# A change to a kernel

A Trainium2 kernel in raw Bass. Each change is traced through the code before it is run; then its result is given, and at the end why.

## The inputs

The reference program's inputs, by name, type and shape:

~~~text
x: float32 [8, 56, 256]
ctx_1024: float32 [8, 1500, 128]
mask_BxS2_bf1: bool [8, 1500]
L0_attn_w_qkv: float32 [768, 256]
L0_attn_w_proj: float32 [256, 256]
L0_attn_b_proj: float32 [256]
L0_xattn_Wq: float32 [256, 2048]
L0_xattn_Wk: float32 [128, 1024]
L0_xattn_Wv: float32 [128, 1024]
L0_xattn_Wo: float32 [2048, 256]
L0_ffn_gate_w: float32 [256, 64]
L0_ffn_bias: float32 [64]
L0_ffn_w_gate: float32 [64, 256, 96]
L0_ffn_w_up: float32 [64, 256, 96]
L0_ffn_w_down: float32 [64, 96, 256]
L0_ffn_ws_gate: float32 [256, 96]
L0_ffn_ws_up: float32 [256, 96]
L0_ffn_ws_down: float32 [96, 256]
~~~

## The kernel

This version passes the check below. Parts that the changes do not touch are left out, as marked.

~~~python
from contextlib import ExitStack
import concourse.bass as bass
from concourse import mybir
F32 = mybir.dt.float32
F16 = mybir.dt.float16
BF16 = mybir.dt.bfloat16
U8 = mybir.dt.uint8
I32 = mybir.dt.int32
ALU = mybir.AluOpType
ACT = mybir.ActivationFunctionType
AX = mybir.AxisListType
P = 128
B, N, C = 8, 56, 256
NT = B // 2
HALF = 64
CC = C // P
# ... lines 17 to 20 left out
SK, D = 1500, 128
KT, KP = 12, 125
QH, GH = 16, 8
NQ = N * QH
QT = NQ // P
NB = 3
KB = SK // NB
TB = KT // NB
PAIR = 2 * QT
TILES = B * QT
E, TOPK, G, KG, F = 64, 6, 8, 4, 96
EG = E // G
CAP = 48
SLOT = 64
GE = 8
NG = E // GE
GP = GE // 2
PAIRS = E // 2
SCALE = 2.5
LN_EPS, DEN_EPS = 1e-5, 1e-15
BIG = 1e30
LOG_P = 6.931471805599453
# ... lines 43 to 59 stand in the diff
        return self.by[f] in (engine, "b")
def decoder_kernel(nc, x, ctx, mask, w_qkv, w_proj, b_proj, Wq, Wk, Wv, Wo, gate_w, bias,
                   w_gate, w_up, w_down, ws_gate, ws_up, ws_down, out):
    with ExitStack() as stack:
        def sb(name, shape, dt):
            return stack.enter_context(nc.sbuf_tensor(name, shape, dt))
        def sem(name):
            return stack.enter_context(nc.semaphore(name))
        def carver(region):
            at = [0]
# ... lines 70 to 85 left out
        cut = carver(ra)
# ... lines 87 to 89 left out
        wqkv_in = cut([6, C], F32, 4)
        wqkvT = cut([CC, 3 * C], F32, 4)
# ... lines 92 to 96 left out
        cut = carver(ra)
# ... lines 98 to 102 left out
        cut = carver(rb)
# ... lines 104 to 108 left out
        aoT = cut([CC, NT * P], F32, 4)
        cut = carver(rb)
        cT = cut([2, 2, SK], F16, 2)
# ... lines 112 to 114 left out
        cut = carver(rc)
        Qt = cut([2, B, NQ], F16, 2)
        cut = carver(rc)
        x2h = cut([2, NT, CC, P], F16, 2)
        disp = cut([2, NT, GE, SLOT], F16, 2)
        xs = cut([2, CC, GE, SLOT], F32, 4)
        dispT = cut([GP, NT * P], F16, 2)
        w_grp = cut([2, NT, GE, 2], F16, 2)
# ... lines 123 to 125 left out
        c16 = sb("c16", [KP, 2, KT, 2, D], F16)
        m_in = sb("m_in", [P, SK], U8)
        mb = sb("mb", [P, 2, SK], BF16)
        W2 = sb("W2", [P, 2, QH, C], F16)
        x_sb = sb("x_sb", [P, NT, C], F32)
        xT = sb("xT", [P, CC, NT * P], F32)
        x1 = sb("x1", [P, NT, C], F32)
        x1T = sb("x1T", [P, CC, NT * P], F32)
        x1T16 = x1T[:].bitcast(F16).rearrange("p s (a t) -> p s a t", a=CC)
        wp_in = sb("wp_in", [P, CC, C], F32)
        wpT = sb("wpT", [P, CC, C], F32)
        bproj = sb("bproj", [P, C], F32)
        ident = sb("ident", [P, P], F32)
        ident16 = sb("ident16", [P, P], F16)
        ones16 = sb("ones16", [P, P], F16)
        before = sb("before", [P, P], F16)
# ... lines 142 to 144 left out
        slots = sb("slots", [P, CAP], F16)
        in_batch = sb("in_batch", [P, 2], F32)
        valid = sb("valid", [P, 1], F32)
# ... lines 148 to 154 left out
        warm = sb("warm", [P, 1], F32)
        on = sb("on", [P, 2, D], F32)
# ... lines 157 to 165 left out
        wsd = sb("wsd", [F, C], F32)
        cut = carver(rb)
        r1 = cut([NT, E], F32, 4)
        r2 = cut([NT, E], F32, 4)
# ... lines 170 to 172 left out
        gs = cut([NT, G + KG], F32, 4)
        gsr = cut([NT, G + KG], F32, 4)
        t8 = cut([NT, 8], F32, 4)
        t6 = cut([NT, 8], F32, 4)
        gsel = cut([NT, G], F32, 4)
        gpen = cut([NT, G], F32, 4)
        sel16 = cut([NT, E], F16, 2)
        w16 = cut([NT, E + GE, 2], F16, 2)
# ... lines 181 to 187 stand in the diff
        h_sb = cut([2, F], F32, 4)
# ... lines 189 to 196 stand in the diff
        ctx_dma, mask_dma = sem("ctx_dma"), sem("mask_dma")
        ew_dma = [sem("ew_dma0"), sem("ew_dma1")]
        out_dma = sem("out_dma")
        pads_zero = sem("pads_zero")
        const_step = sem("const_step")
        consts_set = sem("consts_set")
        dve_const = sem("dve_const")
        filled, emptied_v, emptied_a = sem("filled"), sem("emptied_v"), sem("emptied_a")
        filled2, emptied2_v, emptied2_a = sem("filled2"), sem("emptied2_v"), sem("emptied2_a")
# ... lines 206 to 208 left out
        ao_ready = sem("ao_ready")
        ctx_high = sem("ctx_high")
        ctx_split, mask_bias, q_staged, oT_zero = sem("ctx_split"), sem("mask_bias"), sem("q_staged"), sem("oT_zero")
        scored, p_trans, pv_done, o_trans, cT_trans, proj_done = (
            sem(n) for n in ("scored", "p_trans", "pv_done", "o_trans", "cT_trans", "proj_done"))
        masked, row_max, bias_ready, p_low, recip1, recip_ready, o_norm, pair_sum = (
# ... lines 215 to 223 stand in the diff
        y_filled, y_copied, y_copied_a, yb_filled = sem("y_filled"), sem("y_copied"), sem("y_copied_a"), sem("yb_filled")
        front, mid = Fills(FRONT), Fills(MID)
        def front_wait(eng, name, i=0):
            f = front.at(name, i)
            if front.takes("v", f):
                eng.wait_ge(emptied_v, front.emptied("v", f))
            if front.takes("a", f):
                eng.wait_ge(emptied_a, front.emptied("a", f))
        def mid_wait(eng, name, i=0):
            f = mid.at(name, i)
            if mid.takes("v", f):
                eng.wait_ge(emptied2_v, mid.emptied("v", f))
            if mid.takes("a", f):
                eng.wait_ge(emptied2_a, mid.emptied("a", f))
        def wait_alone(eng, semaphore, value):
            value = value if isinstance(value, int) else eng.to_reg(value)
            eng.wait_ge(consts_set, 8)
            eng.wait_ge(semaphore, value)
# ... lines 242 to 248 stand in the diff
                             x.rearrange("(j k) n c -> k n j c", k=2)[k]).then_inc(x_in, 16)
            sp.dma_start(wp_in[:], w_proj.rearrange("(g p) c -> p g c", p=P)).then_inc(wp_dma, 16)
            sp.dma_start(wk_in, Wk.rearrange("e (g d) -> e g d", d=D)).then_inc(wk_dma, 16)
            sp.dma_start(wq_in, Wq.rearrange("(k p) n -> p k n", p=P)).then_inc(wq_dma, 16)
            sp.dma_start(bproj[:], b_proj.rearrange("(a c) -> a c", a=1).to_broadcast([P, C])).then_inc(bproj_dma, 16)
            sp.dma_start(wv_in, Wv.rearrange("e (g d) -> e g d", d=D)).then_inc(wv_dma, 16)
# ... lines 255 to 289 left out
        def _(pool):
            steps = [0]
            def chained(ins):
                steps[0] += 1
                ins.then_inc(const_step, 1)
                pool.wait_ge(const_step, steps[0])
# ... lines 296 to 342 left out
            pool.wait_ge(pv_done, PAIR * (NT - 1) + QT)
            split_ctx(B, 0)
            pool.wait_ge(pair_sum, NT)
# ... lines 346 to 351 stand in the diff
            def fill(name, i=0):
                f = front.at(name, i)
                if f >= 8:
                    g = f - 8
                    if front.takes("v", g):
                        pe.wait_ge(emptied_v, front.emptied("v", g))
# ... lines 358 to 366 stand in the diff
                                               wqkv_in[:, 3 * half + g, P * c:P * (c + 1)], ident[:])
                last.then_inc(filled, 1)
            pe.wait_ge(x_in, 32)
# ... lines 370 to 435 left out
            for i in range(8):
# ... lines 437 to 441 left out
                last.then_inc(filled, 1)
            pe.wait_ge(ao_ready, 1)
            for c in range(CC):
                o = fill("aoT", c)
# ... lines 446 to 482 stand in the diff
            front_wait(pe, "x1T", 1)
            for h in range(QH):
                o = fill("Qt", h)
                for n, (c, mh, xh) in enumerate([(c, mh, xh) for c in range(CC) for mh, xh in ((0, 0), (0, 1), (1, 0))]):
                    last = nc.tensor.matmul(o[:, 0:B * N], M[:, mh, h, c, :],
# ... lines 488 to 503 stand in the diff
                pe.wait_ge(o_norm, o_read)
                if not (isinstance(i, int) and i == 0):
                    pe.wait_ge(pair_sum, i)
                for h in range(QH):
# ... lines 508 to 513 left out
            def tile_step(i, j, first=False, parts="STPOC"):
                n = PAIR * i + j
                b, par = 2 * i + j // QT, (j // QT) % 2
                cols = slice(P * (j % QT), P * (j % QT + 1))
# ... lines 518 to 608 left out
            last.then_inc(filled2, 1)
            for j in range(NT):
                o = fill2("shgu", j)
                for c in range(CC):
                    last = nc.tensor.matmul(o[:, 0:2 * F], x1T[:, c, P * j:P * (j + 1)], wsgu[:, c, :, :],
# ... lines 614 to 628 stand in the diff
                for k in range(j + 1):
# ... lines 630 to 655 stand in the diff
                    for j in range(NT):
                        last = nc.tensor.matmul(misc2[:, C + 4 * q:C + 4 * (q + 1)],
                                                disp[:, par, j, 2 * q:2 * q + 2, :].rearrange("p e s -> p (e s)"),
# ... lines 659 to 673 stand in the diff
                        pe.wait_ge(dT_copied, n)
                    o = dT_bank.bitcast(F16)[:, 512 * (q % 2):512 * (q % 2 + 1)]
                    for j in range(NT):
                        last = nc.tensor.transpose(o[:, P * j:P * (j + 1)],
                                                   disp[:, par, j, 2 * gq:2 * gq + 2, :].rearrange("p e s -> p (e s)"),
# ... lines 679 to 686 stand in the diff
                    for c in range(CC):
                        for s in range(2):
                            e = 2 * gq + s
                            last = nc.tensor.matmul(gu_bank[SLOT * s:SLOT * (s + 1), q % 2, 0:2 * F],
# ... lines 691 to 704 stand in the diff
                    pe.wait_ge(hT_copied, n)
                    if not (first and q < 2):
                        pe.wait_ge(o_high, n - 1)
                        pe.wait_ge(o_low, n - 1)
                    dq, dp = (q - 1) % GP, ((q - 1) // GP) % 2
                    for s in range(2):
                        last = nc.tensor.matmul(dn_bank[SLOT * s:SLOT * (s + 1), 0:C],
# ... lines 712 to 724 stand in the diff
                pair_step(0, q, first=True)
            with pe.Fori(1, NG // 2) as i:
                for q in range(2 * GP):
                    pair_step(i, q)
# ... lines 729 to 741 left out
        def _(act):
            def take(name, i=0):
                f = front.at(name, i)
# ... lines 745 to 756 stand in the diff
            for c in mine("qT"):
                nc.scalar.activation(qT[:, c, :], take("qT", c), ACT.Relu).then_inc(emptied_a, 1)
            for j in mine("kv"):
                nc.scalar.copy(v_aug[:, j, :, 0:HD],
                               take("kv", j)[:, C:2 * C].rearrange("p (h d) -> p h d", d=HD)).then_inc(emptied_a, 1)
            nc.scalar.copy(wpT[:].rearrange("p a b -> p (a b)"), take("wpT")).then_inc(emptied_a, 1)
# ... lines 763 to 765 left out
            for i in mine("WqT"):
                nc.scalar.copy(wqT[:, 2 * i:2 * i + 2].rearrange("p a b c -> p (a b c)"),
                               take("WqT", i)).then_inc(emptied_a, 1)
            for i in mine("M"):
                nc.scalar.mul(M[:, 0, 2 * i:2 * i + 2].rearrange("p a b c -> p (a b c)"), take("M", i),
                              M_UP * D ** -0.5).then_inc(emptied_a, 1)
            for c in mine("aoT"):
                nc.scalar.copy(aoT[:, c, :], take("aoT", c)).then_inc(emptied_a, 1)
# ... lines 774 to 796 stand in the diff
                b = 2 * i + j // QT
                u = j % QT - (QT - NB)
                if "C" in parts and u >= 0:
                    act.wait_ge(cT_trans, NB * b + u + 1)
                    copy_cT((j // QT + 1) % 2, u, misc.bitcast(F16)).then_inc(cT_copied, 1)
# ... lines 802 to 843 left out
            def take2(name, i=0):
                f = mid.at(name, i)
                act.wait_ge(filled2, f + 1)
                return ps[:, f % 8, :]
            nc.scalar.copy(x1T[:, 1, :], take2("x2T", 1)).then_inc(emptied2_a, 1)
# ... lines 849 to 863 stand in the diff
                    if not (first and q < 2):
# ... lines 865 to 870 stand in the diff
                    act.wait_ge(w_copied, g1 + 1)
                    if not (first and q < 3):
# ... lines 873 to 884 stand in the diff
                for q in range(2 * GP):
                    pair_step(i, q)
            pair_step(NG // 2, 0, parts="N")
            act.wait_ge(y_filled, 2)
            nc.scalar.copy(yT_sb[:, 0, :], ps[:, 0, :]).then_inc(y_copied_a, 1)
            std(4)
        @block.vector
        def _(dve):
            steps = [0]
            def chained(ins):
                steps[0] += 1
                ins.then_inc(dve_step, 1)
                dve.wait_ge(dve_step, steps[0])
            def take(name, i=0):
                f = front.at(name, i)
# ... lines 900 to 906 stand in the diff
                    last = nc.vector.bn_stats(st[:, j, :], src[:, j, :])
                chained(last)
                for j in tiles:
                    last = nc.vector.bn_aggr(mv[:, j, :], st[:, j, :])
                chained(last)
                nc.vector.tensor_scalar(ve[:, w], mv[:, w, 1], LN_EPS, None, ALU.add).then_inc(ln_var, 1)
                dve.wait_ge(ln_std, k)
                chained(nc.vector.reciprocal(rstd[:, w], sd[:, w]))
                for j in tiles:
                    nc.vector.tensor_scalar(dst[:, j, :], src[:, j, :], mv[:, j, 0:1], rstd[:, j:j + 1],
                                            ALU.subtract, ALU.mult).then_inc(ln_out, 1)
            chained(nc.vector.memset(x_sb[32:64, :, :], 0.0))
# ... lines 919 to 925 stand in the diff
            for c in mine("qT"):
                nc.vector.tensor_scalar(qT[:, c, :], take("qT", c), 0.0, None, ALU.max).then_inc(emptied_v, 1)
            dve.wait_ge(dve_const, 1)
            for j in mine("kv"):
# ... lines 930 to 956 left out
            for i in mine("M"):
                o = take("M", i)
                dve.wait_ge(emptied_a, front.emptied("a", front.at("M", i)))
                nc.vector.scalar_tensor_tensor(M[:, 1, 2 * i:2 * i + 2].rearrange("p a b c -> p (a b c)"), o,
                                               M_UP * D ** -0.5, M[:, 0, 2 * i:2 * i + 2].rearrange("p a b c -> p (a b c)"),
                                               ALU.mult, ALU.subtract).then_inc(emptied_v, 1)
            for c in mine("aoT"):
                nc.vector.tensor_copy(aoT[:, c, :], take("aoT", c)).then_inc(emptied_v, 1)
            for j in range(NT):
                last = nc.vector.tensor_tensor(x_sb[:, j, :], x_sb[:, j, :], take("proj", j)[:, 0:C], ALU.add)
# ... lines 967 to 991 stand in the diff
                b, par, tp = 2 * i + j // QT, (j // QT) % 2, j % 2
                if "S" in parts:
                    if j % QT == 0:
# ... lines 995 to 1031 left out
                if ("O" in parts or "X" in parts) and not (first and j < 3):
                    m = (j - 3) % PAIR
                    at = slice(P * (m % QT), P * (m % QT + 1))
# ... lines 1035 to 1055 left out
            def take2(name, i=0):
                f = mid.at(name, i)
                dve.wait_ge(filled2, f + 1)
                return ps[:, f % 8, :]
            nc.vector.tensor_copy(x1T[:, 0, :], take2("x2T", 0)).then_inc(emptied2_v, 1)
# ... lines 1061 to 1097 left out
            chained(last)
            chained(nc.vector.tensor_copy(t6[:, :, 0:TOPK], m8[:, NT:2 * NT, 0:TOPK]))
            for j in range(NT):
                last = nc.vector.match_replace(r4[:, j, :], t6[:, j, :], r3[:, j, :], -3 * BIG)
# ... lines 1102 to 1149 stand in the diff
                        dve.wait_ge(dn_filled, n - 2)
                    nc.vector.tensor_copy(hT[:, (q - 1) % 2, :], misc2[0:F, 0:P]).then_inc(hT_copied, 1)
                if "G" in parts:
                    dve.wait_ge(dT_filled, n + 1)
                    if not (first and q < GP):
                        dve.wait_ge(comb_done, n - GP + 1)
                    nc.vector.tensor_copy(dispT[:, q % GP, :],
                                          dT_bank.bitcast(F16)[:, 512 * (q % 2):512 * (q % 2 + 1)]).then_inc(dT_copied, 1)
                    dve.wait_ge(silu_done, n + 1)
                    if not (first and q < 2):
                        dve.wait_ge(hT_filled, n - 1)
                    nc.vector.tensor_tensor(h_sb[:, q % 2, :], act_g[:, q % 2, :],
                                            gu_bank[:, q % 2, F:2 * F], ALU.mult).then_inc(h_ready, 1)
                if "N" in parts and not (first and q < 1):
                    g1p, dq = ((q - 1) // GP) % 2, (q - 1) % GP
                    dve.wait_ge(o_high, n)
# ... lines 1166 to 1175 stand in the diff
                for q in range(2 * GP):
                    pair_step(i, q)
# ... lines 1178 to 1183 stand in the diff
                                               ps[:, 2 + j // 2, C * (j % 2):C * (j % 2 + 1)], ALU.add)
            chained(last)
            norm(x_sb, x1, 4)
_INS = ["x", "ctx_1024", "mask_BxS2_bf1", "L0_attn_w_qkv", "L0_attn_w_proj", "L0_attn_b_proj", "L0_xattn_Wq",
# ... lines 1188 to 1205 left out
~~~

## The check

Each version is built for the chip and then run in the instruction-level simulator with its race detector on. The run must end, and the outputs must be finite and agree with the reference within bounds. A version can fail by a data race, a semaphore race, a deadlock, NaN or inf, wrong values, a read of memory that it has not written, or a refusal by the build. The simulator fills memory that was never written with NaN and refuses most reads of bytes that still belong to an earlier tile.

## Change 1, to the kernel above

~~~diff
--- before.py
+++ after.py
@@ -43,17 +43,20 @@
 M_UP, W_UP = 64.0, 256.0
 FRONT = [("wqkvT", 4, "va"), ("xT", 2, "va"), ("qT", 2, "va"), ("kv", 4, "b"), ("wpT", 1, "a"),
          ("WkT", 2, "va"), ("G", 8, "v"), ("WqT", 8, "av"), ("lin", 4, "v"), ("M", 8, "b"),
-         ("aoT", 2, "va"), ("proj", 4, "v"), ("WvT", 2, "a"), ("W2", 8, "b"), ("x1T", 2, "b"),
-         ("Qt", 16, "b"), ("cT", NB, "av")]
-MID = [("x2T", 2, "va"), ("logit", 1, "a"), ("shgu", 4, "b"), ("shT", 1, "v"), ("shy", 4, "v"), ("pos", 1, "v")]
+         ("aoT", 2, "va"), ("WvT", 2, "a"), ("proj", 4, "v"), ("W2", 6, "b"), ("x1T", 2, "b"),
+         ("cT", NB, "av"), ("W2", 2, "b"), ("Qt", 16, "b")]
+MID = [("x2T", 2, "va"), ("logit", 1, "a"), ("shgu", 4, "a"), ("shT", 1, "a"), ("shy", 2, "a"), ("pos", 1, "v"),
+       ("shy", 2, "a")]
+EARLY_W2 = range(6)
+LATE_W2 = range(6, 8)
 class Fills:
     def __init__(self, plan):
-        self.first, self.by = {}, []
+        self.where, self.by = {}, []
         for name, n, engines in plan:
-            self.first[name] = len(self.by)
+            self.where.setdefault(name, []).extend(range(len(self.by), len(self.by) + n))
             self.by += [engines[i % len(engines)] for i in range(n)]
     def at(self, name, i=0):
-        return self.first[name] + i
+        return self.where[name][i]
     def emptied(self, engine, f):
         return sum(e in (engine, "b") for e in self.by[:f + 1])
     def takes(self, engine, f):
@@ -181,7 +184,8 @@
         posm = cut([NT, E + GE], F16, 2)
         wsum = cut([NT], F32, 4)
         wrec = cut([NT], F32, 4)
-        sh_g = cut([2, F], F32, 4)
+        sh_g = cut([NT, F], F32, 4)
+        sh_u = cut([NT, F], F32, 4)
         sh_h = cut([NT, F], F32, 4)
         sh_hT = cut([NT * P], F32, 4)[0:F]
         act_g = cut([2, F], F32, 4)
@@ -189,8 +193,9 @@
         hT = cut([2, P], F32, 4)[0:F]
         o_hl = cut([2, 2, C], F16, 2)
         ps = stack.enter_context(nc.psum_tensor("ps", [P, 8, 512], F32))
-        x_in, wqkv_dma, wp_dma, wk_dma, wq_dma, wv_dma, wo_dma, small_dma = (
-            sem(n) for n in ("x_in", "wqkv_dma", "wp_dma", "wk_dma", "wq_dma", "wv_dma", "wo_dma", "small_dma"))
+        x_in, wp_dma, wk_dma, wq_dma, wv_dma, wo_dma, small_dma = (
+            sem(n) for n in ("x_in", "wp_dma", "wk_dma", "wq_dma", "wv_dma", "wo_dma", "small_dma"))
+        wqkv_dma = [sem("wqkv_dma0"), sem("wqkv_dma1")]
         bproj_dma = sem("bproj_dma")
         tiles_set = sem("tiles_set")
         oT_low = sem("oT_low")
@@ -215,9 +220,9 @@
             sem(n) for n in ("masked", "row_max", "bias_ready", "p_low", "recip1", "recip_ready", "o_norm", "pair_sum"))
         exp_done, p_high, o2_done, oT_copied, cT_copied = (
             sem(n) for n in ("exp_done", "p_high", "o2_done", "oT_copied", "cT_copied"))
-        x2_split, routed, sh_act, sh_done = sem("x2_split"), sem("routed"), sem("sh_act"), sem("sh_done")
-        disp_built, xs_filled, xs_a, xs_v, w_filled, w_copied = (
-            sem(n) for n in ("disp_built", "xs_filled", "xs_a", "xs_v", "w_filled", "w_copied"))
+        x2_split, routed, sh_done, x2_summed = sem("x2_split"), sem("routed"), sem("sh_done"), sem("x2_summed")
+        disp_built, w_built, xs_filled, xs_copied, w_filled, w_copied = (
+            sem(n) for n in ("disp_built", "w_built", "xs_filled", "xs_copied", "w_filled", "w_copied"))
         dT_filled, dT_copied, gu_filled, silu_done, h_ready, hT_filled, hT_copied, dn_filled, o_high, o_low, comb_done = (
             sem(n) for n in ("dT_filled", "dT_copied", "gu_filled", "silu_done", "h_ready", "hT_filled", "hT_copied",
                              "dn_filled", "o_high", "o_low", "comb_done"))
@@ -242,7 +247,9 @@
         block = stack.enter_context(nc.Block())
         @block.sync
         def _(sp):
-            sp.dma_start(wqkv_in, w_qkv.rearrange("(g p) c -> p g c", p=P)).then_inc(wqkv_dma, 16)
+            for half in range(2):
+                sp.dma_start(wqkv_in[:, 3 * half:3 * half + 3, :],
+                             w_qkv.rearrange("(g p) c -> p g c", p=P)[:, 3 * half:3 * half + 3, :]).then_inc(wqkv_dma[half], 16)
             sp.wait_ge(pads_zero, 1)
             for k in range(2):
                 sp.dma_start(x_sb[HALF * k:HALF * k + N, :, :],
@@ -346,6 +353,25 @@
             for m, v in ((gs[:, :, G:G + KG], -2 * BIG), (t8, -2 * BIG), (t6, -2 * BIG), (r3[:, :, E:E + 2], -2 * BIG),
                          (w16[:, :, E:, :], 0.0), (posm[:, :, E:], 1000.0), (disp, 0.0), (xs, 0.0)):
                 nc.gpsimd.memset(m, v).then_inc(tiles_set, 1)
+            pool.wait_ge(emptied2_a, mid.emptied("a", mid.at("shgu", NT - 1)))
+            nc.gpsimd.tensor_tensor(sh_h[:], sh_g[:], sh_u[:], ALU.mult).then_inc(sh_done, 1)
+            def build(g, par):
+                for j in range(NT):
+                    last = nc.gpsimd.tensor_tensor(disp[:, par, j, :, 0:CAP],
+                                                   posm[:, j, bass.ds(GE * g, GE)].unsqueeze(2).to_broadcast([P, GE, CAP]),
+                                                   slots[:].unsqueeze(1).to_broadcast([P, GE, CAP]), ALU.is_equal)
+                last.then_inc(disp_built, 1)
+                nc.gpsimd.tensor_copy(w_grp[:, par], w16[:, :, bass.ds(GE * g, GE), :]).then_inc(w_built, 1)
+            pool.wait_ge(w_built, 1)
+            build(1, 1)
+            pool.wait_ge(emptied2_a, mid.emptied("a", mid.at("shy", NT - 1)))
+            nc.gpsimd.tensor_tensor(x_sb[:], x_sb[:], x1[:], ALU.add).then_inc(x2_summed, 1)
+            with pool.Fori(1, NG // 2) as i:
+                for k in range(2):
+                    wait_alone(pool, dT_filled, GP * (2 * i + k - 1))
+                    build(2 * i + k, k)
+            pool.wait_ge(dT_filled, GP * (NG - 1))
+            build(NG, 0)
         @block.tensor
         def _(pe):
             pe.wait_ge(consts_set, 8)
@@ -358,9 +384,10 @@
                     if front.takes("a", g):
                         pe.wait_ge(emptied_a, front.emptied("a", g))
                 return ps[:, f % 8, :]
-            pe.wait_ge(wqkv_dma, 16)
             for i in range(4):
-                c, half = i // 2, i % 2
+                c, half = i % 2, i // 2
+                if c == 0:
+                    pe.wait_ge(wqkv_dma[half], 16)
                 o = fill("wqkvT", i)
                 for g in range(3):
                     last = nc.tensor.transpose(o[:, P * g:P * (g + 1)],
@@ -446,37 +473,51 @@
                 for j in range(NT):
                     last = nc.tensor.transpose(o[:, P * j:P * (j + 1)], ao[:, j, P * c:P * (c + 1)], ident[:])
                 last.then_inc(filled, 1)
-            front_wait(pe, "wpT")
-            front_wait(pe, "aoT", 0)
-            front_wait(pe, "aoT", 1)
-            for j in range(NT):
-                o = fill("proj", j)
-                for c in range(CC):
-                    last = nc.tensor.matmul(o[:, 0:C], aoT[:, c, P * j:P * (j + 1)], wpT[:, c, :],
-                                            start=(c == 0), stop=(c == CC - 1))
-                last.then_inc(filled, 1)
             pe.wait_ge(wv_dma, 16)
             for i in range(2):
                 o = fill("WvT", i)
                 for g in range(4):
                     last = nc.tensor.transpose(o[:, D * g:D * (g + 1)], wv_in[:, 4 * i + g, :], ident[:])
                 last.then_inc(filled, 1)
+            front_wait(pe, "wpT")
+            front_wait(pe, "aoT", 0)
+            front_wait(pe, "aoT", 1)
+            for j in range(NT):
+                o = fill("proj", j)
+                for c in range(CC):
+                    last = nc.tensor.matmul(o[:, 0:C], aoT[:, c, P * j:P * (j + 1)], wpT[:, c, :],
+                                            start=(c == 0), stop=(c == CC - 1))
+                last.then_inc(filled, 1)
             front_wait(pe, "WvT", 0)
             front_wait(pe, "WvT", 1)
             pe.wait_ge(wo_dma, 16)
-            for i in range(8):
+            def multiply_W2(i):
                 o = fill("W2", i)
                 for n in range(2):
                     h = 2 * i + n
                     last = nc.tensor.matmul(o[:, C * n:C * (n + 1)], wvT[:, h // 2, :], wo_in[:, h, :],
                                             start=True, stop=True)
                 last.then_inc(filled, 1)
+            for i in EARLY_W2:
+                multiply_W2(i)
             pe.wait_ge(ln_out, NT)
             for c in range(CC):
                 o = fill("x1T", c)
                 for j in range(NT):
                     last = nc.tensor.transpose(o[:, P * j:P * (j + 1)], x1[:, j, P * c:P * (c + 1)], ident[:])
                 last.then_inc(filled, 1)
+            pe.wait_ge(ctx_split, 1)
+            def transpose_ctx(o, parity, u):
+                for hl in range(2):
+                    for t in range(TB):
+                        at = 512 * hl + P * t
+                        last = nc.tensor.transpose(o[:, at:at + KP], c16[:, parity, TB * u + t, hl, :],
+                                                   ident16[0:KP, 0:KP])
+                return last
+            for u in range(NB):
+                transpose_ctx(fill("cT", u).bitcast(F16), 0, u).then_inc(filled, 1)
+            for i in LATE_W2:
+                multiply_W2(i)
             front_wait(pe, "M", 6)
             front_wait(pe, "M", 7)
             front_wait(pe, "x1T", 0)
@@ -488,16 +529,6 @@
                                             x1T16[:, xh, c, :].rearrange("p (b t) -> p b t", t=HALF)[:, :, 0:N],
                                             start=(n == 0), stop=(n == 3 * CC - 1))
                 last.then_inc(filled, 1)
-            pe.wait_ge(ctx_split, 1)
-            def transpose_ctx(o, parity, u):
-                for hl in range(2):
-                    for t in range(TB):
-                        at = 512 * hl + P * t
-                        last = nc.tensor.transpose(o[:, at:at + KP], c16[:, parity, TB * u + t, hl, :],
-                                                   ident16[0:KP, 0:KP])
-                return last
-            for u in range(NB):
-                transpose_ctx(fill("cT", u).bitcast(F16), 0, u).then_inc(filled, 1)
             score, prob_t, o_bank, misc = ps[:, 0:NB], ps[:, NB:2 * NB], ps[:, 6], ps[:, 7]
             def project(i, o_read):
                 pe.wait_ge(oT_low, PAIR * (i + 1))
@@ -614,15 +645,16 @@
                                             start=(c == 0), stop=(c == CC - 1))
                 last.then_inc(filled2, 1)
             o = fill2("shT")
-            mid_wait(pe, "shgu", NT - 1)
+            pe.wait_ge(sh_done, 1)
             for j in range(NT):
                 last = nc.tensor.transpose(o[0:F, P * j:P * (j + 1)], sh_h[:, j, :], ident[:])
             last.then_inc(filled2, 1)
             mid_wait(pe, "shT")
-            for j in range(NT):
+            def shared_down(j):
                 o = fill2("shy", j)
-                last = nc.tensor.matmul(o[:, 0:C], sh_hT[:, P * j:P * (j + 1)], wsd[:], start=True, stop=True)
-                last.then_inc(filled2, 1)
+                nc.tensor.matmul(o[:, 0:C], sh_hT[:, P * j:P * (j + 1)], wsd[:], start=True, stop=True).then_inc(filled2, 1)
+            shared_down(0)
+            shared_down(1)
             pe.wait_ge(routed, 1)
             o = fill2("pos")
             for j in range(NT):
@@ -630,26 +662,31 @@
                     last = nc.tensor.matmul(o[:, E * j:E * (j + 1)], (before if k == j else ones16)[:],
                                             sel16[:, k, :], start=(k == 0), stop=(k == j))
             last.then_inc(filled2, 1)
+            shared_down(2)
+            shared_down(3)
             mid_wait(pe, "pos")
             mid_wait(pe, "shy", NT - 1)
             y_acc, xs_bank, gu_bank, misc2, dn_bank, dT_bank = ps[:, 0:2], ps[:, 2], ps[:, 3:5], ps[:, 5], ps[:, 6], ps[:, 7]
             for c in range(CC):
                 nc.tensor.matmul(y_acc[:, c, :], zero16[:, 0:P], zero16[:], start=True, stop=False,
                                  skip_group_check=True)
-            def dispatch(g, par, c, first):
-                if c == 0:
+            def dispatch(g, par, piece, first=False):
+                c, half = piece // 2, piece % 2
+                if piece == 0:
                     pe.wait_ge(disp_built, g + 1)
                     if not first:
-                        pe.wait_ge(xs_v, g)
-                else:
-                    pe.wait_ge(xs_a, g + 1)
-                for j in range(NT):
+                        pe.wait_ge(xs_copied, CC * g)
+                if piece == 2:
+                    pe.wait_ge(xs_copied, CC * g + 1)
+                for j in (2 * half, 2 * half + 1):
                     for hl in range(2):
                         last = nc.tensor.matmul(xs_bank[:, 0:GE * CAP], x2h[:, hl, j, c, :],
                                                 disp[:, par, j, :, 0:CAP], start=(j == 0 and hl == 0),
                                                 stop=(j == NT - 1 and hl == 1))
-                last.then_inc(xs_filled, 1)
+                if half == 1:
+                    last.then_inc(xs_filled, 1)
             def slot_weights(g, par, first, n):
+                pe.wait_ge(w_built, g + 1)
                 if not first:
                     pe.wait_ge(hT_copied, n)
                 for q in range(GP):
@@ -659,15 +696,15 @@
                                                 w_grp[:, par, j, 2 * q:2 * q + 2, :].rearrange("p e s -> p (e s)"),
                                                 start=(j == 0), stop=(j == NT - 1))
                 last.then_inc(w_filled, 1)
-            def pair_step(i, q, first=False, parts="DGTCN"):
+            def pair_step(i, q, first=False, parts="GTCN"):
                 n = 2 * GP * i + q
                 g, par, gq = 2 * i + q // GP, (q // GP) % 2, q % GP
                 if "T" in parts and not (first and q < 1):
                     pe.wait_ge(h_ready, n)
                     if not (first and q < 2):
                         pe.wait_ge(hT_copied, n - 1)
-                    if (q - 1) % GP == 2:
-                        pe.wait_ge(w_copied, 2 * i + (q - 1) // GP + 2)
+                    if gq == 0:
+                        pe.wait_ge(w_copied, g + 1)
                     nc.tensor.transpose(misc2[0:F, 0:P], h_sb[:, (q - 1) % 2, :], ident[:]).then_inc(hT_filled, 1)
                 if "G" in parts:
                     if not (first and q < 1):
@@ -679,8 +716,7 @@
                                                    ident16[:])
                     last.then_inc(dT_filled, 1)
                     if gq == 0:
-                        pe.wait_ge(xs_a, g + 1)
-                        pe.wait_ge(xs_v, g + 1)
+                        pe.wait_ge(xs_copied, CC * (g + 1))
                         pe.wait_ge(ew_dma[par], 48 * (i + 1))
                     if not (first and q < 2):
                         pe.wait_ge(h_ready, n - 1)
@@ -691,14 +727,15 @@
                                                     xs[:, par, c, e, :], w_gu[:, par, :, e, F * c:F * (c + 1)],
                                                     start=(c == 0), stop=(c == CC - 1))
                     last.then_inc(gu_filled, 1)
+                    dispatch(g + 1, 1 - par, gq)
                 if "C" in parts and not (first and q < 2):
                     pe.wait_ge(o_high, n - 1)
                     pe.wait_ge(o_low, n - 1)
                     pe.wait_ge(dT_copied, n - 1)
                     for c in range(CC):
                         for hl in range(2):
-                            last = nc.tensor.matmul(y_acc[:, c, :], o_hl[:, q % 2, hl, P * c:P * (c + 1)],
-                                                    dispT[:, (q - 2) % GP, :], start=False, stop=False,
+                            last = nc.tensor.matmul(batches(y_acc[:, c, :]), o_hl[:, q % 2, hl, P * c:P * (c + 1)],
+                                                    batches(dispT[:, (q - 2) % GP, :]), start=False, stop=False,
                                                     skip_group_check=True)
                     last.then_inc(comb_done, 1)
                 if "N" in parts and not (first and q < 1):
@@ -712,13 +749,12 @@
                                                 hT[:, (q - 1) % 2, SLOT * s:SLOT * (s + 1)],
                                                 w_dn[0:F, dp, 2 * dq + s, :], start=True, stop=True)
                     last.then_inc(dn_filled, 1)
-                if "D" in parts and gq == 1:
-                    dispatch(g + 1, 1 - par, 0, False)
-                if "D" in parts and gq == 2:
-                    dispatch(g + 1, 1 - par, 1, False)
+                if "G" in parts and gq == GP - 1:
                     slot_weights(g + 1, 1 - par, False, n)
-            dispatch(0, 0, 0, True)
-            dispatch(0, 0, 1, True)
+            def batches(cols):
+                return cols.rearrange("p (b t) -> p b t", t=HALF)[:, :, 0:N]
+            for piece in range(2 * CC):
+                dispatch(0, 0, piece, first=True)
             slot_weights(0, 0, True, 0)
             pe.wait_ge(w_copied, 1)
             for q in range(2 * GP):
@@ -745,12 +781,12 @@
                 act.wait_ge(filled, f + 1)
                 return ps[:, f % 8, :]
             def mine(name):
-                return [i for i in range(dict((p[0], p[1]) for p in FRONT)[name]) if front.takes("a", front.at(name, i))]
+                return [i for i, f in enumerate(front.where[name]) if front.takes("a", f)]
             def std(k, tiles=slice(0, NT)):
                 act.wait_ge(ln_var, k)
                 nc.scalar.activation(sd[:, tiles], ve[:, tiles], ACT.Sqrt).then_inc(ln_std, 1)
             for i in mine("wqkvT"):
-                nc.scalar.copy(wqkvT[:, i // 2, 384 * (i % 2):384 * (i % 2 + 1)],
+                nc.scalar.copy(wqkvT[:, i % 2, 384 * (i // 2):384 * (i // 2 + 1)],
                                take("wqkvT", i)[:, 0:384]).then_inc(emptied_a, 1)
             for c in mine("xT"):
                 nc.scalar.copy(xT[:, c, :], take("xT", c)).then_inc(emptied_a, 1)
@@ -774,23 +810,28 @@
             for i in mine("WvT"):
                 nc.scalar.copy(wvT[:, 4 * i:4 * i + 4, :].rearrange("p a b -> p (a b)"),
                                take("WvT", i)).then_inc(emptied_a, 1)
-            for i in mine("W2"):
+            def high_W2(i):
                 nc.scalar.mul(W2[:, 0, 2 * i:2 * i + 2, :].rearrange("p a b -> p (a b)"),
                               take("W2", i), W_UP).then_inc(emptied_a, 1)
-                if i == 0:
-                    std(1)
-            nc.scalar.activation(warm[:], ident[:, 0:1], ACT.Exp)
-            for c in mine("x1T"):
-                nc.scalar.copy(x1T16[:, 0, c, :], take("x1T", c)).then_inc(emptied_a, 1)
-            for h in range(QH):
-                nc.scalar.copy(Qt[:, 0].rearrange("p b (t h) -> p b t h", h=QH)[:, :, :, h],
-                               take("Qt", h)[:, 0:B * N].rearrange("p (b t) -> p b t", t=N)).then_inc(emptied_a, 1)
             def copy_cT(dst_par, u, bank16):
                 return nc.scalar.copy(
                     cT[:, dst_par, :, KB * u:KB * (u + 1)].rearrange("p s (t k) -> p s t k", k=KP),
                     bank16.rearrange("p (s t k) -> p s t k", s=2, k=P)[:, :, :, 0:KP])
+            for i in EARLY_W2:
+                high_W2(i)
+                if i == 0:
+                    std(1)
+            for c in mine("x1T"):
+                nc.scalar.copy(x1T16[:, 0, c, :], take("x1T", c)).then_inc(emptied_a, 1)
             for u in mine("cT"):
                 copy_cT(0, u, take("cT", u).bitcast(F16)).then_inc(emptied_a, 1)
+            for i in LATE_W2:
+                high_W2(i)
+            for h in range(QH):
+                nc.scalar.copy(Qt[:, 0].rearrange("p b (t h) -> p b t h", h=QH)[:, :, :, h],
+                               take("Qt", h)[:, 0:B * N].rearrange("p (b t) -> p b t", t=N)).then_inc(emptied_a, 1)
+                if h == 0:
+                    nc.scalar.activation(warm[:], ident[:, 0:1], ACT.Exp)
             prob_t, o_bank, misc = ps[:, NB:2 * NB], ps[:, 6], ps[:, 7]
             def tile_step(i, j, first=False, parts="HEOC"):
                 n = PAIR * i + j
@@ -849,15 +890,18 @@
             nc.scalar.activation(r1[:].rearrange("p a b -> p (a b)"), take2("logit")[:, 0:NT * E],
                                  ACT.Sigmoid).then_inc(emptied2_a, 1)
             for j in range(NT):
-                if j >= 2:
-                    act.wait_ge(sh_done, j - 1)
-                nc.scalar.activation(sh_g[:, j % 2, :], take2("shgu", j)[:, 0:F], ACT.Silu).then_inc(emptied2_a, 1)
+                o = take2("shgu", j)
+                nc.scalar.activation(sh_g[:, j, :], o[:, 0:F], ACT.Silu)
+                nc.scalar.copy(sh_u[:, j, :], o[:, F:2 * F]).then_inc(emptied2_a, 1)
+            nc.scalar.copy(sh_hT[:], take2("shT")[0:F, :]).then_inc(emptied2_a, 1)
+            for j in range(NT):
+                nc.scalar.copy(x_sb[:, j, :], take2("shy", j)[:, 0:C]).then_inc(emptied2_a, 1)
             gu_bank, xs_bank, dn_bank = ps[:, 3:5], ps[:, 2], ps[:, 6]
-            def move_rows(g, par):
-                act.wait_ge(xs_filled, 2 * g + 1)
-                nc.scalar.copy(xs[:, par, 0, :, 0:CAP],
-                               xs_bank[:, 0:GE * CAP].rearrange("p (e s) -> p e s", s=CAP)).then_inc(xs_a, 1)
-            def pair_step(i, q, first=False, parts="GND"):
+            def move_rows(g, par, c):
+                act.wait_ge(xs_filled, CC * g + c + 1)
+                nc.scalar.copy(xs[:, par, c, :, 0:CAP],
+                               xs_bank[:, 0:GE * CAP].rearrange("p (e s) -> p e s", s=CAP)).then_inc(xs_copied, 1)
+            def pair_step(i, q, first=False, parts="GN"):
                 n = 2 * GP * i + q
                 if "G" in parts:
                     act.wait_ge(gu_filled, n + 1)
@@ -865,6 +909,8 @@
                         act.wait_ge(h_ready, n - 1)
                     nc.scalar.activation(act_g[:, q % 2, :], gu_bank[:, q % 2, 0:F],
                                          ACT.Silu).then_inc(silu_done, 1)
+                    if q % 2 == 1:
+                        move_rows(2 * i + q // GP + 1, (q // GP + 1) % 2, q % GP // 2)
                 if "N" in parts and not (first and q < 1):
                     g1, dq = 2 * i + (q - 1) // GP, (q - 1) % GP
                     act.wait_ge(dn_filled, n)
@@ -873,12 +919,10 @@
                         act.wait_ge(comb_done, n - 2)
                     nc.scalar.activation(o_hl[:, (q - 1) % 2, 0, :], dn_bank[:, 0:C], ACT.Copy,
                                          scale=ws_slot[:, g1_par(q), dq:dq + 1]).then_inc(o_high, 1)
-                if "D" in parts and q % GP == 1:
-                    move_rows(2 * i + q // GP + 1, (q // GP + 1) % 2)
             def g1_par(q):
                 return ((q - 1) // GP) % 2
-            act.wait_ge(routed, 2)
-            move_rows(0, 0)
+            for c in range(CC):
+                move_rows(0, 0, c)
             for q in range(2 * GP):
                 pair_step(0, q, first=True)
             with act.Fori(1, NG // 2) as i:
@@ -900,7 +944,7 @@
                 dve.wait_ge(filled, f + 1)
                 return ps[:, f % 8, :]
             def mine(name):
-                return [i for i in range(dict((p[0], p[1]) for p in FRONT)[name]) if front.takes("v", front.at(name, i))]
+                return [i for i, f in enumerate(front.where[name]) if front.takes("v", f)]
             def norm(src, dst, k, tiles=range(NT)):
                 w = slice(tiles[0], tiles[-1] + 1)
                 for j in tiles:
@@ -919,7 +963,7 @@
             nc.vector.memset(x_sb[96:128, :, :], 0.0).then_inc(pads_zero, 1)
             nc.vector.memset(v_aug[:, :, :, HD:VW], 1.0).then_inc(dve_const, 1)
             for i in mine("wqkvT"):
-                nc.vector.tensor_copy(wqkvT[:, i // 2, 384 * (i % 2):384 * (i % 2 + 1)],
+                nc.vector.tensor_copy(wqkvT[:, i % 2, 384 * (i // 2):384 * (i // 2 + 1)],
                                       take("wqkvT", i)[:, 0:384]).then_inc(emptied_v, 1)
             for c in mine("xT"):
                 nc.vector.tensor_copy(xT[:, c, :], take("xT", c)).then_inc(emptied_v, 1)
@@ -967,25 +1011,29 @@
                 last.then_inc(emptied_v, 1)
             dve.wait_ge(emptied_v, front.emptied("v", front.at("proj", NT - 1)))
             norm(x_sb, x1, 1)
-            for i in mine("W2"):
+            def low_W2(i):
                 o = take("W2", i)
                 dve.wait_ge(emptied_a, front.emptied("a", front.at("W2", i)))
                 hi, lo = (W2[:, s, 2 * i:2 * i + 2, :].rearrange("p a b -> p (a b)") for s in range(2))
                 nc.vector.scalar_tensor_tensor(lo, o, W_UP, hi, ALU.mult, ALU.subtract).then_inc(emptied_v, 1)
+            for i in EARLY_W2:
+                low_W2(i)
             for c in mine("x1T"):
                 o = take("x1T", c)
                 dve.wait_ge(emptied_a, front.emptied("a", front.at("x1T", c)))
                 nc.vector.tensor_tensor(x1T16[:, 1, c, :], o, x1T16[:, 0, c, :], ALU.subtract).then_inc(emptied_v, 1)
+            for u in mine("cT"):
+                nc.vector.tensor_copy(
+                    cT[:, 0, :, KB * u:KB * (u + 1)].rearrange("p s (t k) -> p s t k", k=KP),
+                    take("cT", u).bitcast(F16).rearrange("p (s t k) -> p s t k", s=2, k=P)[:, :, :, 0:KP]
+                ).then_inc(emptied_v, 1)
+            for i in LATE_W2:
+                low_W2(i)
             for h in range(QH):
                 o = take("Qt", h)[:, 0:B * N].rearrange("p (b t) -> p b t", t=N)
                 dve.wait_ge(emptied_a, front.emptied("a", front.at("Qt", h)))
                 hi, lo = (Qt[:, s].rearrange("p b (t h) -> p b t h", h=QH)[:, :, :, h] for s in range(2))
                 nc.vector.tensor_tensor(lo, o, hi, ALU.subtract).then_inc(emptied_v, 1)
-            for u in mine("cT"):
-                nc.vector.tensor_copy(
-                    cT[:, 0, :, KB * u:KB * (u + 1)].rearrange("p s (t k) -> p s t k", k=KP),
-                    take("cT", u).bitcast(F16).rearrange("p (s t k) -> p s t k", s=2, k=P)[:, :, :, 0:KP]
-                ).then_inc(emptied_v, 1)
             score, prob_t, o_bank, misc = ps[:, 0:NB], ps[:, NB:2 * NB], ps[:, 6], ps[:, 7]
             def tile_step(i, j, first=False, parts="SRLO"):
                 n = PAIR * i + j
@@ -1102,48 +1150,34 @@
             chained(last)
             chained(nc.vector.tensor_tensor(r2[:], r3[:, :, 0:E], r4[:, :, 0:E], ALU.not_equal))
             chained(nc.vector.tensor_tensor(r1[:], r1[:], r2[:], ALU.mult))
-            nc.vector.tensor_scalar(sel16[:], r2[:], valid[:, 0:1], None, ALU.mult).then_inc(routed, 1)
+            chained(nc.vector.tensor_scalar(sel16[:], r2[:], valid[:, 0:1], None, ALU.mult))
+            nc.vector.sem_inc(routed, 1)
+            nc.vector.tensor_scalar(r2[:], sel16[:], -1000.0, 1000.0, ALU.mult, ALU.add)
             chained(nc.vector.tensor_reduce(wsum[:], r1[:], AX.X, ALU.add))
             chained(nc.vector.reciprocal(wrec[:], wsum[:]))
+            nc.vector.tensor_tensor(posm[:, :, 0:E], take2("pos")[:, 0:NT * E].rearrange("p (j e) -> p j e", e=E),
+                                    r2[:], ALU.add).then_inc(emptied2_v, 1)
+            mid_wait(dve, "pos")
+            for j in range(NT):
+                last = nc.vector.tensor_tensor(disp[:, 0, j, :, 0:CAP],
+                                               posm[:, j, 0:GE].unsqueeze(2).to_broadcast([P, GE, CAP]),
+                                               slots[:].unsqueeze(1).to_broadcast([P, GE, CAP]), ALU.is_equal)
+            last.then_inc(disp_built, 1)
             chained(nc.vector.tensor_tensor(r1[:], r1[:], wrec[:].unsqueeze(2).to_broadcast([P, NT, E]), ALU.mult))
             chained(nc.vector.tensor_scalar(r1[:], r1[:], SCALE, None, ALU.mult))
             chained(nc.vector.tensor_copy(w16[:, :, 0:E, 0], r1[:]))
             chained(nc.vector.tensor_tensor(w16[:, :, 0:E, 1], r1[:], w16[:, :, 0:E, 0], ALU.subtract))
-            chained(nc.vector.tensor_scalar(r2[:], sel16[:], -1000.0, 1000.0, ALU.mult, ALU.add))
-            for j in range(NT):
-                o = take2("shgu", j)
-                mid_wait(dve, "shgu", j) if False else dve.wait_ge(emptied2_a, mid.emptied("a", mid.at("shgu", j)))
-                nc.vector.tensor_tensor(sh_h[:, j, :], sh_g[:, j % 2, :], o[:, F:2 * F], ALU.mult).then_inc(emptied2_v, 1)
-                dve.wait_ge(emptied2_v, mid.emptied("v", mid.at("shgu", j)))
-                nc.vector.sem_inc(sh_done, 1)
-            nc.vector.tensor_copy(sh_hT[:], take2("shT")[0:F, :]).then_inc(emptied2_v, 1)
-            for j in range(NT):
-                nc.vector.tensor_tensor(x_sb[:, j, :], x1[:, j, :], take2("shy", j)[:, 0:C], ALU.add).then_inc(emptied2_v, 1)
-            nc.vector.tensor_tensor(posm[:, :, 0:E], take2("pos")[:, 0:NT * E].rearrange("p (j e) -> p j e", e=E),
-                                    r2[:], ALU.add).then_inc(emptied2_v, 1)
-            dve.wait_ge(emptied2_v, mid.emptied("v", mid.at("pos")))
-            nc.vector.sem_inc(routed, 1)
-            xs_bank, gu_bank, misc2, dn_bank, dT_bank = ps[:, 2], ps[:, 3:5], ps[:, 5], ps[:, 6], ps[:, 7]
-            def build(g, par):
-                for j in range(NT):
-                    nc.vector.tensor_tensor(disp[:, par, j, :, 0:CAP],
-                                            posm[:, j, bass.ds(GE * g, GE)].unsqueeze(2).to_broadcast([P, GE, CAP]),
-                                            slots[:].unsqueeze(1).to_broadcast([P, GE, CAP]), ALU.is_equal)
-                nc.vector.tensor_copy(w_grp[:, par], w16[:, :, bass.ds(GE * g, GE), :]).then_inc(disp_built, 1)
-            def move_rows(g, par):
-                dve.wait_ge(xs_filled, 2 * g + 2)
-                nc.vector.tensor_copy(xs[:, par, 1, :, 0:CAP],
-                                      xs_bank[:, 0:GE * CAP].rearrange("p (e s) -> p e s", s=CAP)).then_inc(xs_v, 1)
+            nc.vector.tensor_copy(w_grp[:, 0], w16[:, :, 0:GE, :]).then_inc(w_built, 1)
+            gu_bank, misc2, dn_bank, dT_bank = ps[:, 3:5], ps[:, 5], ps[:, 6], ps[:, 7]
+            def move_weights(g, par):
                 dve.wait_ge(w_filled, g + 1)
                 wv4 = misc2[:, C:C + 4 * GP].rearrange("p (q e s) -> p q e s", e=2, s=2)
                 for s in range(2):
                     last = nc.vector.tensor_reduce(ws_slot[SLOT * s:SLOT * (s + 1), par, :],
                                                    wv4[SLOT * s:SLOT * (s + 1), :, s, :], AX.X, ALU.add)
                 last.then_inc(w_copied, 1)
-            def pair_step(i, q, first=False, parts="BGTND"):
+            def pair_step(i, q, first=False, parts="GTN"):
                 n = 2 * GP * i + q
-                if "B" in parts and q % GP == 0:
-                    build(2 * i + q // GP + 1, (q // GP + 1) % 2)
                 if "T" in parts and not (first and q < 1):
                     dve.wait_ge(hT_filled, n)
                     if not (first and q < 3):
@@ -1166,10 +1200,9 @@
                     nc.vector.scalar_tensor_tensor(o_hl[:, (q - 1) % 2, 1, :], dn_bank[:, 0:C],
                                                    ws_slot[:, g1p, dq:dq + 1], o_hl[:, (q - 1) % 2, 0, :],
                                                    ALU.mult, ALU.subtract).then_inc(o_low, 1)
-                if "D" in parts and q % GP == 2:
-                    move_rows(2 * i + q // GP + 1, (q // GP + 1) % 2)
-            build(0, 0)
-            move_rows(0, 0)
+                if "G" in parts and q % GP == GP - 1:
+                    move_weights(2 * i + q // GP + 1, (q // GP + 1) % 2)
+            move_weights(0, 0)
             for q in range(2 * GP):
                 pair_step(0, q, first=True)
             with dve.Fori(1, NG // 2) as i:
@@ -1178,6 +1211,7 @@
             pair_step(NG // 2, 0, parts="TN")
             dve.wait_ge(y_filled, 2)
             nc.vector.tensor_copy(yT_sb[:, 1, :], ps[:, 1, :]).then_inc(y_copied, 1)
+            dve.wait_ge(x2_summed, 1)
             dve.wait_ge(yb_filled, 1)
             for j in range(NT):
                 last = nc.vector.tensor_tensor(x_sb[:, j, :], x_sb[:, j, :],
~~~

### Trace

1. Hunks in order.
- FRONT and MID reordered; `Fills.where` holds index lists; W2 split 6 + 2.
- `sh_g` grows to NT rows; `sh_u` added.
- `wqkv_dma` becomes two semaphores. Semaphores `xs_copied`, `w_built`, `x2_summed` are added; `xs_a`, `xs_v`, `sh_act` are dropped.
- The sync queue loads wqkv in halves.
- Pool gains the `sh_h` product, `build` and the `x_sb` sum.
- PE: wqkvT index order; WvT before proj; cT before late W2 and Qt; shared expert reordered; dispatch in four pieces; `slot_weights` at gq 3; `batches` columns.
- ACT: matching drains, shared-expert copies, all `move_rows`.
- DVE: matching drains, routing tail, first build, `move_weights`, final wait.

2. FRONT numbers: aoT 43-44, WvT 45-46, proj 47-50, W2 51-56, x1T 57-58, cT 59-61, W2 62-63, Qt 64-79. Does each engine drain in that order, as `emptied` needs? ACT: aoT, WvT, W2 0-5, x1T, cT 0 and 2, W2 6-7, Qt. DVE: aoT, proj, W2 0-5, x1T, cT 1, W2 6-7, Qt. PE fills in the same order. The counts agree.

3. Can this front stall? The norm on DVE waits `ln_std`, which ACT gives after `high_W2(0)`. PE fills W2 0 (fill 51) once fill 43 (aoT 0) is drained, so ACT proceeds. Fill 55 needs proj 0, drained by DVE before the norm. Fill 59 needs W2 0, which `low_W2(0)` drains after the norm. Nothing circular in the printed lines.

4. wqkv: fills 0,1 are half 0 with c = 0,1; fills 2,3 are half 1. PE waits `wqkv_dma[half]` at c = 0, and each DMA has its own semaphore. Drains write `wqkvT[:, i % 2, 384 * (i // 2)...]`, the same c and half. Consistent.

5. cT is now written before late W2 and Qt are multiplied. Could its region still hold `wvT`, `wo_in` or `M`? cT sits in `rb`, as does `aoT`, whose last PE read (proj) precedes the cT transposes and so `filled`. The other occupants of `rb` are in lines left out, as are the first score waits and whatever `ctx_split` depends on. The printed lines show no overlap; these places stay open rather than faulty. Banks 0-7 now all end as Qt 8-15, and reading Qt data demands those drains.

6. MID: x2T 0-1, logit 2, shgu 3-6, shT 7, shy 8-9, pos 10, shy 11-12. ACT order is x2T 1, logit, shgu, shT, shy 0-3; the `a` count through fill 12 is 11. DVE order is x2T 0, pos, giving 2. PE issues shy 0-1, pos, shy 2-3. A cycle? PE's shT waits `sh_done`; Pool gives it after the seventh fill's predecessors (shgu) are drained by ACT. PE's pos waits `routed`, which DVE raises without any shared-expert result. ACT's shy 2 waits PE after pos, and no DVE step up to the pos drain waits on ACT's shy. It runs through.

7. Shared-expert bytes. ACT writes `sh_g`, then `sh_u` with `.then_inc(emptied2_a, 1)`; the Trainium skill (PSUM page) gives ScalarE a strict FIFO queue, and the increment rides the later instruction. Pool reads only SBUF and multiplies fp32. `x_sb` is overwritten by ACT from shy; the earlier norm read it before `x1`, the transposes and shgu, so order follows through PE. Pool adds `x1` after `emptied2_a` 11, and DVE's last part waits `x2_summed` before touching `x_sb` or `x1`. Pool never touches PSUM.

8. Removal of ACT's `routed` wait: is xs cleared before `move_rows(0, 0, 0)`? ACT's shT copy follows PE's wait on `sh_done`, whose Pool instruction follows all eight memsets. Closed.

9. Routing tail. `r2` is recomputed after the chained `sel16`; the chained reduce and reciprocal complete behind it before posm reads `r2`. posm increments `emptied2_v`, and `mid_wait(dve, "pos")` precedes the disp build. `w_grp[:, 0]` follows the chained `w16`, with `w_built` 1.

10. Two engines increment `disp_built`. DVE's comes first; Pool waits `w_built` 1 before `build(1, 1)`, so the order is fixed. Pool trips: i=1 waits 4, builds 2; waits 8, builds 3; i=3 waits 20 and 24, builds 6 and 7; then 28, builds 8. Totals: 9 on each of `disp_built`, `w_built`. `build(2, 0)` overwrites disp[0] after group 0's four dT transposes, and behind PE's dispatch and weights of group 0. PE needs `disp_built` 3 at n=4, `dT_filled` 4 comes at n=3. The last dispatch at n=28 needs 9, available after `dT_filled` 28 from n=27.

11. xs bank 2. First dispatch: pieces 0,1 raise `xs_filled` to 1; piece 2 waits `xs_copied` 1, met by ACT; then 2. Step n=0 waits 2, piece 0 of group 1 waits 2. n=1 raises `xs_filled` to 3; ACT at q=1 waits 3 after its silu, and raises `xs_copied` to 3; piece 2 at n=2 waits 3. n=3 gives 4, needed at n=4. PE's T at n=2 waits `h_ready` 2, needing silu 2, issued before ACT blocks. No cycle. At n=31 ACT waits `xs_filled` 18, given by group 8's piece 3.

12. misc2 bank 5. `slot_weights` at n=3 waits `hT_copied` 3, raised by DVE at step 3 before `move_weights`. DVE then waits `w_filled` 2 and raises `w_copied` 2; PE's T at n=4 waits g + 1 = 2. Last: g=8 waits 9; DVE's count is 1 + 8 = 9. The ws_slot half being overwritten was last read at q=0, where DVE waited `o_high`; ACT's new reads wait `w_copied, g1 + 1`.

13. `batches` takes [P, 8, 56] on both y_acc and dispT. The zero matmul covers all 512 columns, so pads stay zero and written. Banks 0-7 are drained by `mid_wait` on pos and shy 3 before it.

14. Growth of `rb` is 768 + 1536 = 2304 bytes per partition; its capacity is not printed.

15. Every printed handshake closes. The riskiest new access is Pool's overwrite of `disp` and `w_grp`, closed by `wait_alone(pool, dT_filled, GP * (2 * i + k - 1))`. The residual risk is the cT move against unprinted carving and attention waits. The forecast is a pass.

Verdict before the run: it passes the check (chance of passing: 71 in 100).

### Result

The version was refused by the build.

~~~text
AssertionError: tensor_tensor on nc.gpsimd: is_equal with in0 dt.float16, in1 dt.float16 and out dt.float16 has no Pool-engine datapath: with a floating-point out the Pool engine runs only pow, or add, subtract and mult on floating-point inputs (neuron-cc: NCC_IBIR766 "the Pool engine only supports pow/add/subtract/mult for float TensorTensor", or NCC_IXCG966 / NCC_IXCG083 when in0 is a 32- or 64-bit integer); use nc.vector.tensor_tensor
  line 1237, in kernel: decoder_kernel(nc, *args, y)
  line 296, in decoder_kernel: @block.gpsimd
  line 366, in _: build(1, 1)
  line 360, in build: last = nc.gpsimd.tensor_tensor(disp[:, par, j, :, 0:CAP],
~~~

## Trying a fix

The message says that `nc.gpsimd.tensor_tensor` has no `is_equal` with float16 inputs and output: with a floating-point output the Pool engine runs only pow, add, subtract and mult. The traceback names `build(1, 1)` and the `disp` line, so the change's move of `build` from DVE to Pool set it off. The other new Pool operations are a float32 `mult`, a float32 `add` and the `w_grp` copy; the first two are allowed and the copy is no `tensor_tensor`. A repair can make the comparison on DVE for groups 1 to 8, once each. PE now dispatches group g + 1 from step 4g, so the build belongs at the head of that DVE step. The `w_grp` copy and its waits can stay on Pool.

~~~diff
--- before.py
+++ after.py
@@ -357,9 +357,4 @@
             nc.gpsimd.tensor_tensor(sh_h[:], sh_g[:], sh_u[:], ALU.mult).then_inc(sh_done, 1)
             def build(g, par):
-                for j in range(NT):
-                    last = nc.gpsimd.tensor_tensor(disp[:, par, j, :, 0:CAP],
-                                                   posm[:, j, bass.ds(GE * g, GE)].unsqueeze(2).to_broadcast([P, GE, CAP]),
-                                                   slots[:].unsqueeze(1).to_broadcast([P, GE, CAP]), ALU.is_equal)
-                last.then_inc(disp_built, 1)
                 nc.gpsimd.tensor_copy(w_grp[:, par], w16[:, :, bass.ds(GE * g, GE), :]).then_inc(w_built, 1)
             pool.wait_ge(w_built, 1)
@@ -1177,6 +1172,14 @@
                                                    wv4[SLOT * s:SLOT * (s + 1), :, s, :], AX.X, ALU.add)
                 last.then_inc(w_copied, 1)
+            def build(g, par):
+                for j in range(NT):
+                    last = nc.vector.tensor_tensor(disp[:, par, j, :, 0:CAP],
+                                                   posm[:, j, bass.ds(GE * g, GE)].unsqueeze(2).to_broadcast([P, GE, CAP]),
+                                                   slots[:].unsqueeze(1).to_broadcast([P, GE, CAP]), ALU.is_equal)
+                last.then_inc(disp_built, 1)
             def pair_step(i, q, first=False, parts="GTN"):
                 n = 2 * GP * i + q
+                if "G" in parts and q % GP == 0:
+                    build(2 * i + q // GP + 1, (q // GP + 1) % 2)
                 if "T" in parts and not (first and q < 1):
                     dve.wait_ge(hT_filled, n)
~~~

DVE made this comparison before the change. `disp_built` still totals 9: the first build plus eight steps. At step 4g DVE has already waited for `dT_filled` 4g, which frees the half being overwritten, and the build itself waits for nothing, so PE's wait for `disp_built` g + 2 closes no cycle. `w_built` also totals 9, Pool's increments following DVE's. What remains is a second fault hidden by the build refusal, chiefly in region sizes or the early cT writes. Chance of passing: 70 in 100.

The patched version passed the check.

The run confirms that the build now accepts the kernel and that the check passes; the patched version was not run on a chip. The patch cures the fault. It gives up one part of the change, the comparison on Pool beside DVE's own work, and keeps the `w_grp` copies, the `sh_h` product and the `x_sb` sum there. `build(1, 1)` could also stand before DVE's step 0, since `disp[:, 1]` is free then.

## Why change 1 failed

The deciding rule comes from the build's message: Pool's float-output `tensor_tensor` has a short list of ALU operations, and a comparison is outside it. The assertion fires while the kernel is traced, before any schedule exists.

Before the change the same call was `nc.vector.tensor_tensor`; the engine alone protected it.

On a chip. The build refuses this version, so no program exists and nothing reaches a chip.

The trace in hindsight. Step 10 went wrong. It followed Pool's trips ("Pool waits `w_built` 1 before `build(1, 1)`") and counted semaphores, while taking for granted that Pool can execute the comparison. Step 7 looked at Pool's F32 multiply and at PSUM access, but no step asked whether Pool has the compare.

The printed lines were enough for a reader who knows the Pool rule: `posm = cut([NT, E + GE], F16, 2)`, `slots = sb("slots", [P, CAP], F16)` and `disp = cut([2, NT, GE, SLOT], F16, 2)` give the dtypes. The diff also shows the call being moved from `nc.vector`.

Step 10's counts recount correctly: 1 + 8 = 9 on each of `disp_built` and `w_built`, and both totals stay 9 in the patched version. Step 14's 768 + 1536 = 2304 bytes holds as well. Step 15 named the ordering of Pool's overwrite as the riskiest access, which is the right place but the wrong property. The cT move that it left as the residual risk passed the check in the patched version. Step 15's forecast of a pass was false, because it rested on the handshakes alone.

To carry over. When an elementwise instruction moves from the Vector engine to Pool, check its ALU operation together with its input and output dtypes against what Pool runs before counting semaphores. A float-output `tensor_tensor` there takes pow, or add, subtract and mult on floating-point inputs, not `is_equal`.
